# A change to a kernel

A Trainium2 kernel in raw Bass. Each change is traced through the code before it is run; then its result is given, and at the end why.

## The inputs

From the reference program:

~~~python
kernel_name = 'mk_vit_tower_cls_d2_tok_img256_r4_6039fd'
~~~

The reference program's inputs, by name, type and shape:

~~~text
x: float32 [32, 3, 128, 128]
cls_tok: float32 [1, 1, 64]
L0_tok_Wp: float32 [768, 64]
L0_tok_bp: float32 [64]
L0_tok_W1: float32 [2, 64]
L0_tok_b1: float32 [64]
L0_tok_W2: float32 [64, 64]
L0_tok_b2: float32 [64]
L0_attn_Wq: float32 [64, 512]
L0_attn_bq: float32 [512]
L0_attn_Wk: float32 [64, 512]
L0_attn_bk: float32 [512]
L0_attn_Wv: float32 [64, 512]
L0_attn_bv: float32 [512]
L0_attn_Wu: float32 [512, 64]
L0_attn_bu: float32 [64]
L0_ffn_Wr: float32 [64, 8]
L0_ffn_br: float32 [8]
L0_ffn_W1: float32 [8, 64, 64]
L0_ffn_b1: float32 [8, 64]
L0_ffn_g1: float32 [8, 64]
L0_ffn_be1: float32 [8, 64]
L0_ffn_m1: float32 [8, 64]
L0_ffn_v1: float32 [8, 64]
L0_ffn_W2: float32 [8, 64, 64]
L0_ffn_b2: float32 [8, 64]
L0_ffn_g2: float32 [8, 64]
L0_ffn_be2: float32 [8, 64]
L0_ffn_m2: float32 [8, 64]
L0_ffn_v2: float32 [8, 64]
L0_ffn_Wo: float32 [8, 64, 64]
L0_ffn_bo: float32 [8, 64]
L1_attn_p_ri: float32 [64, 2]
L1_attn_q_ri: float32 [64, 2]
L1_attn_lambda_ri: float32 [64, 2]
L1_attn_B_ri: float32 [64, 64, 2]
L1_attn_Ct_ri: float32 [64, 64, 2]
L1_attn_D: float32 [1, 1, 64]
L1_attn_log_step: float32 [64]
L1_ffn_gate_w: float32 [64, 8]
L1_ffn_gate_b: float32 [8]
L1_ffn_w1: float32 [8, 64, 256]
L1_ffn_b1: float32 [8, 256]
L1_ffn_w2: float32 [8, 256, 64]
L1_ffn_b2: float32 [8, 64]
~~~

## The kernel

This version passes the check below. Parts that the changes do not touch are left out, as marked.

~~~python
from contextlib import ExitStack
import numpy as np
import concourse.bass as bass
from concourse import mybir
B, CH, IMG, P = 32, 3, 128, 16
D = 64
NG = IMG // P
NPOS = NG * NG
L = NPOS + 1
KT = CH * P * P // 128
NH = 8
G = 4
GB = B // G
PAIRS = B // 2
NE = 8
EP = NE // 2
F = 256
CAP = -(-5 * B * L // (4 * NE))
SC = -(-CAP // 128)
SP = -(-CAP // SC)
SL = SC * SP
DROP = 1.0e6
LN_EPS, BN_EPS = 1e-5, 1e-3
RSC = 2.0 ** -24
KW = D + L + 1
BCH = [(0, 7), (7, 7), (14, 6), (20, 6), (26, 6)]
# ... lines 27 to 29 left out
ALU = mybir.AluOpType
ACT = mybir.ActivationFunctionType
X = mybir.AxisListType.X
def shape_constants():
    l = np.arange(L)
    tau = np.tan(np.pi * l / L)
    c128 = np.zeros((128, 128 + L + 128), np.float32)
    c128[:, :128] = np.eye(128)
    c128[:, 128:128 + L] = 2.0 * RSC * tau[None]
# ... lines 39 to 46 left out
    chained = np.tile((np.arange(B // 2) > 0) * 1.0, NE)
    first = np.tile(NE - np.arange(NE), B // 2)
    cl = np.concatenate([np.cos(ang) * used, np.sin(ang) * used, tau[:, None], tri], axis=1)
    cr = np.tile(np.concatenate([chained, first]), (L, 1))
    n = np.arange(NPOS)
    xy = np.stack([n // NG / (NG - 1), n % NG / (NG - 1), np.ones(NPOS)])
    sel = np.zeros((NE, EP, 128))
    for e in range(NE):
        sel[e, e // 2, 64 * (e % 2):64 * (e % 2) + 64] = 1.0
    return {"c128": c128, "cl": cl.astype(np.float32), "cr": cr.astype(np.float32), "cxy": xy.astype(np.float32),
            "csel": sel.reshape(NE, EP * 128).astype(np.float32)}
def build(nc, t, out):
    kd = nc.dram_tensor("kernel_windows", (L, D, L), F32, kind="Internal").ap()
    slots = nc.dram_tensor("expert_slots", (NE * SL, D), F32, kind="Internal").ap()
    yslots = nc.dram_tensor("expert_out", (NE * SL, D), F32, kind="Internal").ap()
    ctx = ExitStack()
    with ctx:
        def sb(name, shape, dt=F32):
            return ctx.enter_context(nc.sbuf_tensor(name, shape, dt))
        def sem(name):
            return ctx.enter_context(nc.semaphore(name))
        ps = ctx.enter_context(nc.psum_tensor("ps", [128, 8, 512], F32))
# ... lines 69 to 105 left out
        c128 = sb("c128_sb", [128, 128 + L + 128])
        ident, ttab, cmask = c128[:, 0:128], c128[:, 128:128 + L], c128[:, 128 + L:192 + L]
        ident2 = c128[:, 192 + L:]
        cl = sb("cl_sb", [L, 2 * KW + 1 + L])
# ... lines 110 to 141 left out
        wtmp = sb("wtmp", [128, 2, 32])
        zeros = sb("zeros", [128, 256])
        va, vb = sb("va", [128, 32, 2, 8]), sb("vb", [128, 32, 2, 8])
        ks = rs[0:L, 4864:4864 + 8 * D].rearrange("p (c h) -> p c h", c=8)
# ... lines 146 to 160 left out
        wb = sb("wb", [128, EP, L])
        bow = sb("bow", [L, D])
        gwa = sb("gwa", [L, NE])
        ra = rs[0:L, 0:1536].rearrange("p (a n) -> p a n", a=6)
        ohb = sb("ohb", [L, 256], BF16)
        rb = rs[0:L, 1536:1536 + 12 * B].rearrange("p (a b) -> p a b", a=12)
        ixs, ixg = sb("ixs", [128, PAIRS], U32), sb("ixg", [128, PAIRS], U32)
        crow = sb("crow", [L, 2, B], U32)
        ics, icg, cc = sb("ics", [B, 1], U32), sb("icg", [B, 1], U32), sb("cc", [B, 1])
        cp_ = sb("cp_", [128, PAIRS])
        cl_in, ft_part = sem("cl_in"), sem("ft_part")
        cst_in, tok_in, qkv_in, s4_in, cls_in = (sem(n) for n in ("cst_in", "tok_in", "qkv_in", "s4_in", "cls_in"))
        bn_in, ffn_in, moe_in = sem("bn_in"), sem("ffn_in"), sem("moe_in")
        x_in = [sem(f"x_in{i}") for i in range(2 * CH)]
        wp_in = sem("wp_in")
        w2_zero = sem("w2_zero")
        set_v, set_p = sem("set_v"), sem("set_p")
        wt_done, wt_cp, mn_done, mn_cp = sem("wt_done"), sem("wt_cp"), sem("mn_done"), sem("mn_cp")
        r_done, r_cp, pos_done, pos_cp = sem("r_done"), sem("r_cp"), sem("pos_done"), sem("pos_cp")
        bt_done, bt_cp = sem("bt_done"), sem("bt_cp")
        bn_done, bn_cp, bn_pow, bn_ok = sem("bn_done"), sem("bn_cp"), sem("bn_pow"), sem("bn_ok")
        vstep = sem("vstep")
        g_exp, g_outer, g_shift, g_sq, g_recip, g_prod = (sem(n) for n in (
            "g_exp", "g_outer", "g_shift", "g_sq", "g_recip", "g_prod"))
        g_den, vab_ok, kk_done, kk_cp, at_ok, kx_done, kx_ok = (sem(n) for n in (
            "g_den", "vab_ok", "kk_done", "kk_cp", "at_ok", "kx_done", "kx_ok"))
        kd_out, t_in, t_zero = sem("kd_out"), sem("t_in"), sem("t_zero")
        xr_ok, xt_done, xt_cv, xt_ca = sem("xr_ok"), sem("xt_done"), sem("xt_cv"), sem("xt_ca")
        emb_done, et_cp, lt_done, h0_ok = sem("emb_done"), sem("et_cp"), sem("lt_done"), sem("h0_ok")
        ln_mean, ln_vs, ln_cen, ln_pow, ln_u = (sem(n) for n in ("ln_mean", "ln_vs", "ln_cen", "ln_pow", "ln_u"))
        ut_done, ut_cp = sem("ut_done"), sem("ut_cp")
        z_done, z_cp, v_done, v_cp = sem("z_done"), sem("z_cp"), sem("v_done"), sem("v_cp")
        s_done, msk_ok, mx_ok, sub_ok, exp_ok, sum_ok, rc_ok, p_ok = (sem(n) for n in (
            "s_done", "msk_ok", "mx_ok", "sub_ok", "exp_ok", "sum_ok", "rc_ok", "p_ok"))
        pt_done, pt_cp, pv_done, bu_add, o_add = (sem(n) for n in ("pt_done", "pt_cp", "pv_done", "bu_add", "o_add"))
        ft_ok, lg_done, rt_exp, w_ok, wtt_done, wtt_cp, wb_done, wb_cp, bow_add = (sem(n) for n in (
            "ft_ok", "lg_done", "rt_exp", "w_ok", "wtt_done", "wtt_cp", "wb_done", "wb_cp", "bow_add"))
        l1_done, r1_ok, l2_done, r2_ok, wm_ok, l3_step, y3_cp, yt_done, y_add = (sem(n) for n in (
            "l1_done", "r1_ok", "l2_done", "r2_ok", "wm_ok", "l3_step", "y3_cp", "yt_done", "y_add"))
        cv_done, cv_add, cls_add = sem("cv_done"), sem("cv_add"), sem("cls_add")
        gt_done, gt_sub, gt_exp, oh_ok, pre_done, idx_ok, co_ok = (sem(n) for n in (
            "gt_done", "gt_sub", "gt_exp", "oh_ok", "pre_done", "idx_ok", "co_ok"))
        ixg_ok = sem("ixg_ok")
        z_out, sc_out, xe_one, w1_zero = sem("z_out"), sem("sc_out"), sem("xe_one"), sem("w1_zero")
        xb_in = [sem(f"xb_in{i}") for i in range(4)]
        xe_done, xe_cp, f1_done, f1_ca, f1_cv, f2_done, yb_ok, y_out = (sem(n) for n in (
            "xe_done", "xe_cp", "f1_done", "f1_ca", "f1_cv", "f2_done", "yb_ok", "y_out"))
        yg_in = [sem(f"yg_in{g}") for g in range(G)]
        yc_in, uc_in, hc_in, ic_in, icc_in = sem("yc_in"), sem("uc_in"), sem("hc_in"), sem("ic_in"), sem("icc_in")
        up_ok, hp_ok, fin_ok, o_out = sem("up_ok"), sem("hp_ok"), sem("fin_ok"), sem("o_out")
        def bank(i, n=512, rows=128, at=0):
            return ps[0:rows, i, at:at + n]
        def grp(x, g):
            return x[:, GB * g:GB * g + GB]
        def pairs_of(x, a, g=0, n=B):
            return x[:, GB * g + a:GB * g + n:2]
        def variances(i):
            return i + 1 if i <= 2 * G else i
        def turn_bank(i, q):
            return {2 * G - 2: 4 + q, 2 * G - 1: 5 + 2 * q}.get(i, q)
        def by_scalar(r):
            return r % 2 == 1 or (r >= 4 * CH and r % 4 == 2)
        def patches_moved(r, scalar):
            return sum(by_scalar(i) == scalar for i in range(r + 1))
        def move_patches(eng, r):
            c, k, g = r // 4, (r % 4) // 2, r % 2
            out_ = xt[:, 2 * (c % CH) + k, :, :, 4 * g:4 * g + 4].rearrange("p b y x -> p x (b y)")
            in_ = bank(r % 4).rearrange("p (x n) -> p x n", x=4)
            return eng.copy(out_, in_) if by_scalar(r) else eng.tensor_copy(out_, in_)
        block = ctx.enter_context(nc.Block())
        @block.sync
        def _(sp):
            for c in range(2 * CH):
                src = t["x"][16 * (c // CH):16 * (c // CH) + 16, c % CH].rearrange("b (g y) x -> b g (y x)", g=NG)
                if c >= NX:
                    sp.wait_ge(xr_ok, 2 * (c - NX + 1))
                q = 2048 * (c % NX)
                sp.dma_start(rx[:, q:q + 2048], src).then_inc(x_in[c], 16)
            sp.dma_start(cl[:, :], t["cl"]).then_inc(cl_in, 16)
            for j, name in enumerate(("v1", "g1", "b1", "m1", "be1", "v2", "g2", "b2", "m2", "be2")):
                sp.dma_start(bnr[EP * j:EP * j + EP, :],
                             t["L0_ffn_" + name].rearrange("(p e) h -> p (e h)", e=2)).then_inc(bn_in, 16)
            sp.wait_ge(set_p, N_SET_P)
            for q in range(NE * SC // 4):
                sp.dma_start(slots.rearrange("(p q c) d -> q p (c d)", p=SP, c=4)[q], zeros[0:SP, :]).then_inc(z_out, 16)
            sp.dma_start(wra[0:D, :], t["L0_ffn_Wr"]).then_inc(ffn_in, 16)
            sp.dma_start(wra[D:L, :], t["L0_ffn_br"].unsqueeze(0)).then_inc(ffn_in, 16)
            sp.dma_start(bof[:, :], t["L0_ffn_bo"]).then_inc(ffn_in, 16)
            sp.wait_ge(kk_done, 1)
            sp.dma_start(w1r[0:D, :, :], t["L0_ffn_W1"].rearrange("e d h -> d e h")).then_inc(ffn_in, 16)
            sp.dma_start(wof[:, :, :], t["L0_ffn_Wo"].rearrange("(p e) h d -> (e h) p d", e=2)).then_inc(ffn_in, 16)
            sp.dma_start(csel[:, :], t["csel"]).then_inc(ffn_in, 16)
            sp.wait_ge(w2_zero, 1)
            for q in range(2):
                sp.dma_start(w2f[D * q:D * q + D, :, D * q:D * q + D],
                             t["L0_ffn_W2"].rearrange("(p e) h k -> e h p k", e=2)[q]).then_inc(ffn_in, 16)
            sp.wait_ge(kx_ok, 1)
            windows = bass.AP(kx[:, :].tensor, kx[:, D:D + 1].offset, [kx[:, :].ap[0], [-1, D], [1, D]])
            sp.dma_start(kd[0:D, :, 0:D].rearrange("m h l -> h m l"), windows).then_inc(kd_out, 16)
            sp.dma_start(kd[D:L].rearrange("a h l -> h (a l)"), kx[:, D + 1:KW]).then_inc(kd_out, 16)
            sp.wait_ge(kd_out, 32)
            sp.dma_start(toep[0:D, :, 0:D], kd[0:D, :, 0:D]).then_inc(t_in, 16)
            sp.dma_start(toep[D:L, :, :], kd[D:L]).then_inc(t_in, 16)
            sp.wait_ge(pv_done, PAIRS)
            sp.dma_start(cr, t["cr"]).then_inc(moe_in, 16)
            sp.dma_start(gwa[0:D, :], t["L1_ffn_gate_w"]).then_inc(moe_in, 16)
            sp.dma_start(gwa[D:L, :], t["L1_ffn_gate_b"].unsqueeze(0)).then_inc(moe_in, 16)
            sp.wait_ge(w1_zero, 1)
            sp.dma_start(w1e[0:D, :, :], t["L1_ffn_w1"].rearrange("e d f -> d e f")).then_inc(moe_in, 16)
            sp.dma_start(w1e[D:L, :, :], t["L1_ffn_b1"].unsqueeze(0)).then_inc(moe_in, 16)
            sp.dma_start(w2e[:, :, :, :], t["L1_ffn_w2"].rearrange("e (f p) d -> p e f d", p=128)).then_inc(moe_in, 16)
            sp.dma_start(b2e[:, :, :], t["L1_ffn_b2"].partition_broadcast(128)).then_inc(moe_in, 16)
            sp.wait_ge(ln_u, 4 * G)
            sp.dma_start(uc, uu[D:L, :, :]).then_inc(uc_in, 16)
            sp.dma_start(hc, hh[D:L, :, :]).then_inc(hc_in, 16)
            sp.wait_ge(idx_ok, 5)
            sp.dma_start(ics[:, :], crow[D:L, 0, :]).then_inc(ic_in, 16)
            sp.wait_ge(ixg_ok, 3)
            sp.dma_start(icg[:, :], crow[D:L, 1, :]).then_inc(ic_in, 16)
            sp.wait_ge(co_ok, 1)
            sp.dma_start(cc[:, :], rb[D:L, 10, :]).then_inc(icc_in, 16)
            sp.wait_ge(sc_out, 16 * (PAIRS + 1))
            for q in range(4):
                n = NE // 4
                sp.dma_start(xb[0:SP, SC * n * q:SC * n * (q + 1), :].rearrange("p (e c) d -> p e (c d)", e=n),
                             slots[SL * n * q:SL * n * (q + 1), :].rearrange("(e p c) d -> p e (c d)", e=n, c=SC)[0:SP]
                             ).then_inc(xb_in[q], 16)
            for e in range(NE):
                sp.wait_ge(yb_ok, e + 1)
                sp.dma_start(yslots[SL * e:SL * e + SL, :].rearrange("(p c) d -> p (c d)", c=SC)[0:SP],
                             yb[0:SP, SC * e:SC * e + SC, :].rearrange("p c d -> p (c d)")).then_inc(y_out, 16)
            sp.wait_ge(fin_ok, 1)
            sp.dma_start(out[:, 0, :], hc).then_inc(o_out, 16)
            for c, (p0, n) in enumerate(OCH):
                sp.wait_ge(fin_ok, c + 2)
                for a in range(2):
                    sp.dma_start(out[2 * p0 + a:2 * (p0 + n):2, 1:L, :].rearrange("b l d -> l b d"),
                                 hp[D * a:D * a + D, p0:p0 + n, :]).then_inc(o_out, 16)
            sp.wait_ge(o_out, 16 * 9)
        @block.gpsimd
        def _(po):
            po.dma_start(cxy[:, :], t["cxy"]).then_inc(tok_in, 16)
            po.dma_start(w1t[0:2, :], t["L0_tok_W1"]).then_inc(tok_in, 16)
            po.dma_start(w1t[2:3, :], t["L0_tok_b1"].unsqueeze(0)).then_inc(tok_in, 16)
            po.dma_start(w2t[0:D, :], t["L0_tok_W2"]).then_inc(tok_in, 16)
            po.dma_start(w2t[D:L, :], t["L0_tok_b2"].unsqueeze(0)).then_inc(tok_in, 16)
            po.dma_start(bpt[:, :], t["L0_tok_bp"].unsqueeze(0)).then_inc(tok_in, 16)
            for n, (tile, value) in enumerate(((ones[:, :], 1.0), (rr[D:L, :], 1.0), (expo[:, :], -0.5),
                                (mm_[:, :, :], 0.0), (nn_[:, :, :, :], 0.0), (ut[D:128, :, :], 0.0),
                                (ut[D:L, :, :], 1.0), (zeros[:, :], 0.0),
                                (va[:, :, :, :], 0.0), (vb[:, :, :, :], 0.0))):
                po.memset(tile, value).then_inc(set_p, 1)
                po.wait_ge(set_p, n + 1)
            po.dma_start(hh[D:L, :, :], t["cls_tok"].rearrange("a b d -> (a b) d").broadcast_to([B, D]).unsqueeze(0)
                         ).then_inc(cls_in, 16)
            po.dma_start(bub[:, :], t["L0_attn_bu"].partition_broadcast(L)).then_inc(cls_in, 16)
            for r, name in ((lam, "lambda"), (pri, "p"), (qri, "q")):
                for q in range(2):
                    po.dma_start(r[D * q:D * q + D, :], t[f"L1_attn_{name}_ri"]).then_inc(s4_in, 16)
            for q in range(2):
                po.dma_start(lsb[D * q:D * q + D, :],
                             t["L1_attn_log_step"][32 * q:32 * q + 32].partition_broadcast(D)).then_inc(s4_in, 16)
            for q, name in enumerate(("B", "Ct")):
                po.dma_start(bct[:, q], t[f"L1_attn_{name}_ri"].rearrange("(a h) n r -> h a n r", a=2)).then_inc(s4_in, 16)
            po.dma_start(dcol[:, :], t["L1_attn_D"].rearrange("a b h -> (a b h)").unsqueeze(1)).then_inc(s4_in, 16)
            def centre(i):
                po.wait_ge(ln_mean, i + 1)
                g = i % G
                if i >= 3 * G:
                    po.wait_ge(cv_done, 4)
                elif i >= G:
                    po.wait_ge(ut_done, 2 * (i - G) + 2)
                po.tensor_tensor(grp(uu, g), grp(hh, g), lmean[:, GB * i:GB * i + GB, :].broadcast_to([L, GB, D]),
                                 ALU.subtract).then_inc(ln_cen, 1)
            def root(i, n):
                po.wait_ge(ln_vs, variances(i))
                v = slice(GB * i, GB * (i + n))
                po.tensor_tensor(lrs[:, v, 0], lvs[:, v, 0], expo[0:L, 0:GB * n], ALU.pow).then_inc(ln_pow, 1)
            def norm(p):
                po.wait_ge(rc_ok, p + 1)
                if p >= 2:
                    po.wait_ge(pt_done, p - 1)
                po.tensor_tensor(pp[p % 2].rearrange("p (h j) -> p h j", h=NH),
                                 sx[p % 3].rearrange("p (h j) -> p h j", h=NH),
                                 rc[:, p % 3].unsqueeze(2).broadcast_to([128, NH, 64]), ALU.mult).then_inc(p_ok, 1)
            def bias_u(g):
                po.wait_ge(ln_cen, g + 1)
                po.wait_ge(cls_in, 32)
                po.tensor_tensor(grp(hh, g), grp(hh, g), bub[:, :].unsqueeze(1).broadcast_to([L, GB, D]),
                                 ALU.add).then_inc(bu_add, 1)
# ... lines 351 to 362 left out
                    po.wait_ge(kk_done, 1)
                    po.memset(w2f[:, :, :], 0.0).then_inc(w2_zero, 1)
                    po.wait_ge(w2_zero, 1)
                    po.memset(w1r[D:128, :, :], 0.0).then_inc(w2_zero, 1)
                    po.wait_ge(w2_zero, 2)
                if p < PAIRS:
                    norm(p)
                if 1 <= p <= 8:
                    po.wait_ge(g_recip, p)
                    v = slice(4 * (p - 1), 4 * p)
                    po.tensor_tensor(g_winv[:, v], g_w[:, v], g_inv[:, v], ALU.mult).then_inc(g_prod, 1)
                if p == 8:
                    po.wait_ge(bn_cp, 3)
                    for i in range(2):
                        po.tensor_tensor(bna[:, 2 * i, :], bn[:, 5 * i, :], expo[:, 0:EP], ALU.pow).then_inc(bn_pow, 1)
                if p in CENTRE2:
                    centre(G + CENTRE2.index(p))
                    root(G + CENTRE2.index(p), 1)
            po.wait_ge(wb_cp, 2)
            for g in range(G):
                po.wait_ge(ln_cen, G + g + 1)
                po.tensor_tensor(grp(hh, g), grp(hh, g), bow[:, :].unsqueeze(1).broadcast_to([L, GB, D]),
                                 ALU.add).then_inc(bow_add, 1)
            po.wait_ge(bow_add, G)
            po.memset(xe[D:128, :, :], 0.0).then_inc(xe_one, 1)
            po.wait_ge(xe_one, 1)
            po.memset(xe[D:L, :, :], 1.0).then_inc(xe_one, 1)
            po.wait_ge(xe_one, 2)
            po.memset(w1e[D:128, :, :], 0.0).then_inc(w1_zero, 1)
            po.wait_ge(w1_zero, 1)
            for i, n in ((2 * G, 2), *((j, 1) for j in range(2 * G + 2, 4 * G))):
                if i not in (3 * G - 1, 3 * G + 1):
                    centre(i)
                if n == 2:
                    centre(i + 1)
                root(i, n)
            po.wait_ge(z_out, 16 * NE * SC // 4)
            for c in range(PAIRS):
                if c % (PAIRS // 2) == 0:
                    po.wait_ge(up_ok, G * (2 * c // PAIRS + 1))
                    po.wait_ge(idx_ok, 4 * c // PAIRS + 2)
                po.indirect_dma_start(out=slots, out_offset=bass.IndirectOffsetOnAxis(ap=ixs[:, c:c + 1], axis=0),
                                      in_=up[:, c, :], in_offset=None, bounds_check=NE * SL - 1,
                                      oob_is_err=False).then_inc(sc_out, 16)
            po.wait_ge(uc_in, 16)
            po.wait_ge(ic_in, 32)
            po.indirect_dma_start(out=slots, out_offset=bass.IndirectOffsetOnAxis(ap=ics[:, :], axis=0),
                                  in_=uc, in_offset=None, bounds_check=NE * SL - 1,
                                  oob_is_err=False).then_inc(sc_out, 16)
            po.wait_ge(y_out, 16 * NE)
            po.indirect_dma_start(out=yc, out_offset=None, in_=yslots,
                                  in_offset=bass.IndirectOffsetOnAxis(ap=icg[:, :], axis=0),
                                  bounds_check=NE * SL - 1, oob_is_err=False).then_inc(yc_in, 16)
            for c in range(PAIRS):
                po.indirect_dma_start(out=yg[:, c, :], out_offset=None, in_=yslots,
                                      in_offset=bass.IndirectOffsetOnAxis(ap=ixg[:, c:c + 1], axis=0),
                                      bounds_check=NE * SL - 1, oob_is_err=False).then_inc(yg_in[max(i for i in range(4) if OCH[i][0] <= c)], 16)
        @block.scalar
        def _(sc):
            sc.dma_start(c128[:, :], t["c128"]).then_inc(cst_in, 16)
            sc.dma_start(wp[:, :, :], t["L0_tok_Wp"].rearrange("(k p) d -> p k d", p=128)).then_inc(wp_in, 16)
            for w, n in zip(wqkv, "qkv"):
                sc.dma_start(w[0:D, :], t[f"L0_attn_W{n}"]).then_inc(qkv_in, 16)
                sc.dma_start(w[D:L, :], t[f"L0_attn_b{n}"].unsqueeze(0)).then_inc(qkv_in, 16)
            sc.dma_start(wu[:, :, :], t["L0_attn_Wu"].rearrange("(h e) d -> e h d", h=NH)).then_inc(qkv_in, 16)
            def patches(c):
                for r in range(4 * c, 4 * c + 4):
                    if by_scalar(r):
                        sc.wait_ge(xt_done, r + 1)
                        move_patches(sc, r).then_inc(xt_ca, 1)
            def embedded(a):
                sc.wait_ge(emb_done, a + 1)
                sc.copy(et[:, a, :], bank(4)).then_inc(et_cp, 1)
            def turned(i, attention):
                for q in range(2):
                    sc.wait_ge(ut_done, 2 * i + q + 1)
                    if i == 0 and q == 0:
                        sc.wait_ge(set_p, N_SET_P)
                    b0 = GB * (i % G) + 4 * q
                    src = bank(turn_bank(i, q), 4 * L, D).rearrange("p (b l) -> p b l", b=4)
                    if attention:
                        sc.copy(ut[0:D, b0:b0 + 4, 1:L], src[:, :, 0:D])
                        sc.copy(ut[0:D, b0:b0 + 4, 0:1], src[:, :, D:L]).then_inc(ut_cp, 1)
                    else:
                        sc.copy(ut[0:D, b0:b0 + 4, :], src).then_inc(ut_cp, 1)
            def keys(g, h):
                sc.wait_ge(z_done, NH * g + h + 1)
                sc.copy(zz[g][:, :, h, :], bank(h % 2).rearrange("p (b j) -> p b j", b=GB)).then_inc(z_cp, 1)
            def values(g, q):
                sc.wait_ge(v_done, 4 * g + q + 1)
                b0 = GB * g + 2 * q
                sc.copy(vv[:, b0:b0 + 2].rearrange("p b h d -> p (b h d)"), bank(2)).then_inc(v_cp, 1)
            def expo_(p):
                sc.wait_ge(sub_ok, p + 1)
                sc.activation(sx[p % 3], sx[p % 3], ACT.Exp, scale=float(D) ** -0.5).then_inc(exp_ok, 1)
            def ptcopy(p):
                sc.wait_ge(pt_done, p + 1)
                if p >= 2:
                    sc.wait_ge(pv_done, p - 1)
                sc.copy(pt[p % 2], bank(5)).then_inc(pt_cp, 1)
            def relu1(k):
                sc.wait_ge(l1_done, k + 1)
                if k >= 2:
                    sc.wait_ge(l2_done, k - 1)
                if k == 0:
                    sc.wait_ge(bn_ok, 2)
                    sc.wait_ge(pv_done, 12)
                n = BCH[k // EP][1] * L
                sc.activation(h1[k % 2][:, 0:n], bank(k % 2, n), ACT.Relu, bias=bna[:, 1, k % EP:k % EP + 1],
                              scale=bna[:, 0, k % EP:k % EP + 1]).then_inc(r1_ok, 1)
            def relu2(k):
                sc.wait_ge(l2_done, k + 1)
                if k == 4:
                    sc.wait_ge(pv_done, PAIRS)
                if k >= 8:
                    sc.wait_ge(wm_ok, k - 7)
                n = BCH[k // EP][1] * L
                sc.activation(h2[k % 8][:, 0:n], bank(2 + k % 2, n), ACT.Relu, bias=bna[:, 3, k % EP:k % EP + 1],
                              scale=bna[:, 2, k % EP:k % EP + 1]).then_inc(r2_ok, 1)
            def mixed(c):
                sc.wait_ge(l3_step, 2 * (c + 1))
                if c >= 2:
                    sc.wait_ge(yt_done, c - 1)
                n = BCH[c][1] * L
                sc.copy(y3[c % 2][:, 0:n], bank(4 + c % 2, n)).then_inc(y3_cp, 1)
            steps = EP * len(BCH)
            def experts(k):
                if k < steps:
                    relu1(k)
                if 1 <= k <= steps:
                    relu2(k - 1)
                if k in (2, 5):
                    turned(2 * G - (2 if k == 2 else 1), False)
                if k == 7:
                    sc.wait_ge(rt_exp, 1)
                    sc.activation(rt[:, 8:16], bank(6, NE, L), ACT.Exp, bias=rt[:, 0:1],
                                  accum_out=rt[:, 1:2]).then_inc(rt_exp, 1)
                if k in STEP3[1::2]:
                    mixed(STEP3[1::2].index(k))
# ... lines 502 to 513 left out
            sc.activation(g_inv, g_w, ACT.Square).then_inc(g_sq, 1)
            turned(0, True)
            for q in range(4):
                keys(0, 2 * q)
                keys(0, 2 * q + 1)
                values(0, q)
            for p in range(PAIRS + 2):
                g, r = p // 4 + 1, p % 4
                prep = g < G
                if prep and r == 0:
                    turned(g, True)
                if prep:
                    keys(g, 2 * r)
# ... lines 527 to 535 left out
                if p in TURN2:
                    turned(G + TURN2.index(p), False)
            for k in range(2, STEP3[-1] + 1):
                experts(k)
# ... lines 540 to 545 left out
            def gate_exp(s):
                sc.wait_ge(gt_sub, s + 1)
                e_ = ra[:, 0, 128 * s:128 * s + 128]
                sc.activation(e_, e_, ACT.Exp).then_inc(gt_exp, 1)
            def rows(g):
                for a in range(2):
                    sc.copy(up[D * a:D * a + D, 4 * g:4 * g + 4, :],
                            pairs_of(uu[0:D], a, g, GB)).then_inc(up_ok, 1)
            turned(2 * G, False)
            rows(0)
            turned(2 * G + 1, False)
            rows(1)
            gate_exp(0)
            for g in (2, 3):
                turned(2 * G + g, False)
            for g in (2, 3):
                rows(g)
            gate_exp(1)
            for a in range(2):
                sc.copy(hp[D * a:D * a + D, :, :], pairs_of(hh[0:D], a)).then_inc(hp_ok, 1)
            sc.wait_ge(xe_one, 2)
            for e in range(NE + 1):
                if e < NE:
# ... lines 569 to 576 left out
        def _(ve):
            steps = [0]
            def chain(ins):
                ins.then_inc(vstep, 1)
                steps[0] += 1
                ve.wait_ge(vstep, steps[0])
            def mean(i):
                g = i % G
                v = slice(GB * i, GB * i + GB)
                for b in range(GB):
                    m = ve.bn_stats(bst[:, i, b, :], hh[:, GB * g + b, :])
                chain(m)
                chain(ve.tensor_tensor(lsum[:, v, :], bst[:, i, :, 1:3], bst[:, i, :, 4:6], ALU.add))
                ve.tensor_scalar(lmean[:, v, 0], lsum[:, v, 0], 0.5, None, ALU.mult).then_inc(ln_mean, 1)
            def var(i, n=1):
                v = slice(GB * i, GB * (i + n))
                half_mean = bst[:, i:i + n, :, :].rearrange("p i b s -> p (i b) s")
                chain(ve.tensor_tensor(ldif[:, v, 0], half_mean[:, :, 1], half_mean[:, :, 4], ALU.subtract))
                chain(ve.scalar_tensor_tensor(lsqd[:, v, 0], ldif[:, v, 0], D / 4.0, ldif[:, v, 0], ALU.mult, ALU.mult))
                chain(ve.tensor_tensor(lsqd[:, v, 0], lsqd[:, v, 0], lsum[:, v, 1], ALU.add))
                ve.tensor_scalar(lvs[:, v, 0], lsqd[:, v, 0], 1.0 / D, LN_EPS, ALU.mult, ALU.add).then_inc(ln_vs, 1)
            def own_centre(i):
                ve.tensor_tensor(grp(uu, i % G), grp(hh, i % G),
                                 lmean[:, GB * i:GB * i + GB, :].broadcast_to([L, GB, D]),
                                 ALU.subtract).then_inc(ln_cen, 1)
            def scale(i):
                ve.wait_ge(ln_pow, variances(i))
                ve.wait_ge(ln_cen, i + 1)
                ve.tensor_tensor(grp(uu, i % G), grp(uu, i % G),
                                 lrs[:, GB * i:GB * i + GB, :].broadcast_to([L, GB, D]), ALU.mult).then_inc(ln_u, 1)
            def rearranged(c):
                ve.wait_ge(x_in[c], 16)
                if c >= 2:
                    ve.wait_ge(xt_done, 4 * (c - 1))
                for k in range(2):
                    ve.tensor_copy(xr[c % 2][:, k].rearrange("p g (y x) -> p g y x", y=8),
                                   ximg[:, c % NX, 8 * k:8 * k + 8, :].rearrange("p y (g x) -> p g y x", g=NG)
                                   ).then_inc(xr_ok, 1)
            def patches(c):
                for r in range(4 * c, 4 * c + 4):
                    if not by_scalar(r):
                        ve.wait_ge(xt_done, r + 1)
                        move_patches(ve, r).then_inc(xt_cv, 1)
            def tokens(g):
                ve.wait_ge(lt_done, g + 1)
                if g == 0:
                    ve.wait_ge(pos_cp, 1)
                    ve.wait_ge(cls_in, 32)
                ve.tensor_tensor(grp(hh[0:NPOS], g), bank(5 - g % 2, 512, NPOS).rearrange("p (b d) -> p b d", b=GB),
                                 posb[:, :].unsqueeze(1).broadcast_to([NPOS, GB, D]), ALU.add).then_inc(h0_ok, 1)
                ve.wait_ge(h0_ok, g + 1)
# ... lines 628 to 713 left out
            def by_head(x):
                return x.rearrange("p (h j) -> p h j", h=NH)
            def rowmax(p):
                ve.wait_ge(s_done, p + 1)
                if p >= 3:
                    ve.wait_ge(p_ok, p - 2)
                ve.tensor_tensor(by_head(sx[p % 3]), by_head(bank(3 + p % 2)),
                                 cmask.unsqueeze(1).broadcast_to([128, NH, 64]), ALU.add).then_inc(msk_ok, 1)
                ve.wait_ge(msk_ok, p + 1)
                ve.tensor_reduce(mx[:, p % 3], by_head(sx[p % 3]), X, ALU.max).then_inc(mx_ok, 1)
                ve.wait_ge(mx_ok, p + 1)
                ve.tensor_tensor(by_head(sx[p % 3]), by_head(sx[p % 3]),
                                 mx[:, p % 3].unsqueeze(2).broadcast_to([128, NH, 64]), ALU.subtract).then_inc(sub_ok, 1)
            def rowsum(p):
                ve.wait_ge(exp_ok, p + 1)
                ve.tensor_reduce(mx[:, p % 3], by_head(sx[p % 3]), X, ALU.add).then_inc(sum_ok, 1)
                ve.wait_ge(sum_ok, p + 1)
                ve.reciprocal(rc[:, p % 3], mx[:, p % 3]).then_inc(rc_ok, 1)
            def attended(g):
                ve.wait_ge(pv_done, 4 * (g + 1))
                ve.wait_ge(bu_add, g + 1)
                for a in range(2):
                    h = pairs_of(hh[0:NPOS], a, g, GB)
                    ve.tensor_tensor(h, h, ps[D * a:D * a + D, 7, 0:256].rearrange("p (b d) -> p b d", d=D),
                                     ALU.add).then_inc(o_add, 1)
                ve.wait_ge(o_add, 2 * g + 2)
            def feature(g):
                ve.wait_ge(ut_cp, 2 * (G + g) + 2)
                ve.tensor_reduce(fpart[:, :, g], grp(ut[0:L], g).rearrange("p b l -> p l b"), X, ALU.add).then_inc(ft_part, 1)
            def batch_norm(part):
                if part == 0:
# ... lines 745 to 747 left out
                    for i in range(2):
                        ve.tensor_scalar(bn[:, 5 * i], bn[:, 5 * i], BN_EPS, None, ALU.add).then_inc(bn_cp, 1)
                else:
                    ve.wait_ge(bn_pow, 2)
                    for i in range(2):
# ... lines 753 to 758 left out
            def tt(dst, x, y, op):
                chain(ve.tensor_tensor(dst, x, y, op))
            def at_roots(part):
# ... lines 762 to 777 left out
                elif part == 1:
# ... lines 779 to 785 left out
                    tt(a_[6], a_[6], a_[4], ALU.mult)
                else:
                    tt(a_[5], k_[0], a_[5], ALU.subtract)
                    tt(a_[6], k_[1], a_[6], ALU.subtract)
# ... lines 790 to 823 left out
            ve.wait_ge(lg_done, 1)
            ve.tensor_reduce(rt[:, 0:1], bank(6, NE, L), X, ALU.max, negate=True).then_inc(rt_exp, 1)
            ve.wait_ge(rt_exp, 2)
            chain(ve.reciprocal(rt[:, 2:3], rt[:, 1:2]))
# ... lines 828 to 833 left out
            def weigh(k):
                ve.wait_ge(r2_ok, k + 1)
                if k >= 4:
                    ve.wait_ge(l3_step, (k - 4) // 2 + 1)
                if k == 0:
                    ve.wait_ge(wb_cp, 2)
                nb = BCH[k // EP][1]
                ve.tensor_tensor(h2w[k % 4][:, 0:nb * L].rearrange("p (b l) -> p b l", b=nb),
                                 h2[k % 8][:, 0:nb * L].rearrange("p (b l) -> p b l", b=nb),
                                 wb[:, k % EP].unsqueeze(1).broadcast_to([128, nb, L]), ALU.mult).then_inc(wm_ok, 1)
            def fed(c):
                b0, nb = BCH[c]
                ve.wait_ge(yt_done, c + 1)
                if c == 0:
                    ve.wait_ge(bow_add, G)
                ve.tensor_tensor(hh[:, b0:b0 + nb], hh[:, b0:b0 + nb],
                                 bank(6 + c % 2, nb * D, L).rearrange("p (b d) -> p b d", b=nb),
                                 ALU.add).then_inc(y_add, 1)
                ve.wait_ge(y_add, c + 1)
            for k in range(EP * len(BCH) + 4):
                if k < EP * len(BCH):
                    weigh(k)
                if k == 2:
# ... lines 857 to 898 left out
            HB = B // 2
            def be(x):
                return x.rearrange("p (b e) -> p b e", e=NE)
            def eb(x):
                return x.rearrange("p (e b) -> p b e", b=HB)
            def over(x):
                return x.unsqueeze(2).broadcast_to([L, HB, NE])
# ... lines 906 to 971 left out
            def guarded(h, y, probability, ok, r1, r2):
                chain(ve.tensor_tensor(y, y, probability, ALU.mult))
                chain(ve.tensor_scalar(ok, y, 0.0, 0.0, ALU.mult, ALU.is_equal))
                chain(ve.tensor_scalar(r1, y, 0.0, 1.0e4, ALU.is_gt, ALU.mult))
                chain(ve.tensor_scalar(r2, y, 0.0, -1.0e4, ALU.is_lt, ALU.mult))
                chain(ve.tensor_tensor(r1, r1, r2, ALU.add))
                chain(ve.copy_predicated(r1, ok, y))
                ve.tensor_tensor(h, h, r1, ALU.add).then_inc(fin_ok, 1)
# ... lines 980 to 991 left out
        def _(pe):
            def turn_patches(c):
                for k in range(2):
                    pe.wait_ge(xr_ok, 2 * c + k + 1)
                    for g in range(2):
                        r = 4 * c + 2 * k + g
                        if r >= 4:
                            pe.wait_ge(xt_ca if by_scalar(r - 4) else xt_cv, patches_moved(r - 4, by_scalar(r - 4)))
                        for x in range(4):
                            m = pe.transpose(bank(r % 4, 128, 128, 128 * x), xr[c % 2][:, k, 4 * g + x, :], ident)
                        m.then_inc(xt_done, 1)
            def embed(a):
                pe.wait_ge(xt_cv, patches_moved(12 * a + 11, False))
                pe.wait_ge(xt_ca, patches_moved(12 * a + 11, True))
                if a:
                    pe.wait_ge(h0_ok, 2)
                for k in range(KT):
                    for q in range(2):
                        m = pe.matmul(ps[D * q:D * q + D, 4, :], wp[:, k, :],
                                      xt[:, k, GB * q:GB * q + GB].rearrange("p b y x -> p (b y x)"),
                                      start=(k == 0), stop=(k == KT - 1))
                m.then_inc(emb_done, 1)
            def turn_tokens(g):
                pe.wait_ge(et_cp, g // 2 + 1)
                if g >= 2:
                    pe.wait_ge(h0_ok, g - 1)
                q = D * (g % 2)
                for b in range(GB):
                    m = pe.transpose(bank(5 - g % 2, D, NPOS, D * b), et[q:q + D, g // 2, NPOS * b:NPOS * b + NPOS],
                                     ident[q:q + D, q:q + D])
                m.then_inc(lt_done, 1)
            def turn_norm(i):
                pe.wait_ge(ln_u, i + 1)
                for q in range(2):
                    for j in range(4):
                        m = pe.transpose(bank(turn_bank(i, q), L, D, L * j), uu[:, GB * (i % G) + 4 * q + j, :],
                                         ident[0:L, 0:L])
                    m.then_inc(ut_done, 1)
            def keys(g, h):
                if h >= 2:
                    pe.wait_ge(z_cp, NH * g + h - 1)
                else:
                    pe.wait_ge(ut_cp, 2 * g + 2)
                pe.matmul(bank(h % 2), mm_[:, h, :], grp(ut, g)[:, :, 0:D],
                          start=True, stop=True).then_inc(z_done, 1)
            def values(g, q):
                if 4 * g + q >= 1:
                    pe.wait_ge(v_cp, 4 * g + q)
                for b in range(2):
                    for a in range(2):
                        m = pe.matmul(ps[D * a:D * a + D, 2, 256 * b:256 * b + 256],
                                      ut[:, GB * g + 2 * q + b, 0:D],
                                      nn_[:, a].rearrange("p h d -> p (h d)"), start=True, stop=True)
                m.then_inc(v_done, 1)
            pe.wait_ge(cst_in, 16)
# ... lines 1047 to 1052 left out
            pe.wait_ge(set_p, 2)
            pe.matmul(bank(6, NPOS, D), w1t[:, :], cxy[:, :], start=True, stop=True).then_inc(r_done, 1)
            pe.wait_ge(r_cp, 1)
            pe.matmul(bank(7, D, NPOS), rr[:, :], w2t[:, :], start=True, stop=False)
            pe.matmul(bank(7, D, NPOS), ones[:, :], bpt[:, :], start=False, stop=True).then_inc(pos_done, 1)
            for g in range(2):
                turn_tokens(g)
# ... lines 1060 to 1062 left out
            pe.wait_ge(pos_cp, 1)
            pe.wait_ge(xt_cv, patches_moved(23, False))
            pe.wait_ge(xt_ca, patches_moved(23, True))
            for i in range(6):
                for j in range(4):
                    h = 4 * (i % 2) + j
                    m = pe.transpose(bank(WTB[i], L, D, L * j), wqkv[i // 2][:, D * h:D * h + D], ident[0:L, 0:L])
                m.then_inc(wt_done, 1)
            pe.wait_ge(s4_in, 16 * N_S4)
            pe.wait_ge(h0_ok, 1)
            for i in range(4):
                m = pe.transpose(bank(5, 32, 128, 32 * i),
                                 bct[:, i // 2, :, :, i % 2].rearrange("p a n -> p (a n)"), ident[0:32, 0:32])
            m.then_inc(bt_done, 1)
            embed(1)
            pe.wait_ge(wt_cp, 6)
            for h in range(NH):
                m = pe.matmul(bank(6 + h // 4, L, L, L * (h % 4)), wt[1][:, h, :], wt[0][:, h, :], start=True, stop=True)
                if h % 4 == 3:
                    m.then_inc(mn_done, 1)
            for h in range(NH):
                m = pe.matmul(bank(2, D, L, D * h), wt[2][:, h, :], wu[:, h, :], start=True, stop=True)
            m.then_inc(mn_done, 1)
            turn_norm(0)
# ... lines 1087 to 1094 left out
            def scores(p):
                if p == 0:
                    pe.wait_ge(h0_ok, G)
                if p >= 2:
                    pe.wait_ge(msk_ok, p - 1)
                pe.wait_ge(z_cp, NH * (p // 4) + NH)
                for a in range(2):
                    b = 2 * p + a
                    m = pe.matmul(ps[D * a:D * a + D, 3 + p % 2, :], ut[:, b, 1:L],
                                  zz[b // GB][:, b % GB].rearrange("p h j -> p (h j)"), start=True, stop=True)
                m.then_inc(s_done, 1)
            def turn_probs(p):
                pe.wait_ge(p_ok, p + 1)
                if p >= 1:
                    pe.wait_ge(pt_cp, p)
                for j in range(4):
                    m = pe.transpose(bank(5, 128, 128, 128 * j), pp[p % 2][:, 128 * j:128 * j + 128], ident)
                m.then_inc(pt_done, 1)
            def attend(p):
                pe.wait_ge(pt_cp, p + 1)
                pe.wait_ge(v_cp, p + 1)
                if p % 4 == 0 and p:
                    pe.wait_ge(o_add, p // 2)
                for j in range(4):
                    for a in range(2):
                        m = pe.matmul(ps[D * a:D * a + D, 7, D * (p % 4):D * (p % 4) + D],
                                      pt[p % 2][:, 128 * j + D * a:128 * j + D * a + D],
                                      vv[:, 2 * p + a, j, :], start=(j == 0), stop=(j == 3))
                m.then_inc(pv_done, 1)
            def layer1(k):
                if k >= 2:
                    pe.wait_ge(r1_ok, k - 1)
                b0, nb = BCH[k // EP]
                a = k % EP
                pe.wait_ge(ut_cp, 2 * G + (b0 + nb - 1) // 4 + 1)
                pe.matmul(bank(k % 2, nb * L), w1r[:, 2 * a:2 * a + 2, :].rearrange("p e h -> p (e h)"),
                          ut[:, b0:b0 + nb].rearrange("p b l -> p (b l)"), start=True, stop=True).then_inc(l1_done, 1)
            def layer2(k):
                pe.wait_ge(r1_ok, k + 1)
                if k == 0:
                    pe.wait_ge(v_cp, 4 * G)
                    pe.wait_ge(msk_ok, PAIRS - 1)
                if k >= 2:
                    pe.wait_ge(r2_ok, k - 1)
                n = BCH[k // EP][1] * L
                pe.matmul(bank(2 + k % 2, n), w2f[:, k % EP, :], h1[k % 2][:, 0:n],
                          start=True, stop=True).then_inc(l2_done, 1)
            def layer3(k):
                pe.wait_ge(wm_ok, k + 1)
                c, a = k // EP, k % EP
                if a == 1 and c >= 2:
                    pe.wait_ge(y3_cp, c - 1)
                n = BCH[c][1] * L
                for q in range(2):
                    m = pe.matmul(ps[D * q:D * q + D, 4 + c % 2, 0:n], wof[:, a - 1 + q, :],
                                  h2w[(k - 1 + q) % 4][:, 0:n], start=(a == 1), stop=(a == EP - 1))
                m.then_inc(l3_step, 1)
            def turn_mixed(c):
                pe.wait_ge(y3_cp, c + 1)
                if c >= 2:
                    pe.wait_ge(y_add, c - 1)
                if c < 2:
                    pe.wait_ge((kx_ok, wb_cp)[c], c + 1)
                for b in range(BCH[c][1]):
                    m = pe.matmul(bank(6 + c % 2, D, L, D * b), y3[c % 2][:, L * b:L * b + L], ident2,
                                  start=True, stop=True)
                m.then_inc(yt_done, 1)
            def experts(k):
                if k < EP * len(BCH):
                    layer1(k)
                if 1 <= k <= EP * len(BCH):
                    layer2(k - 1)
                if k == 2:
                    turn_norm(2 * G - 2)
                if k == 5:
                    pe.wait_ge(o_add, 2 * G)
                    pe.wait_ge(ut_cp, 4 * G - 2)
                    turn_norm(2 * G - 1)
                if k == 7:
                    pe.wait_ge(ft_ok, 1)
                    pe.wait_ge(kk_cp, 1)
                    pe.matmul(bank(6, NE, L), feat[:, :], wra[:, :], start=True, stop=True).then_inc(lg_done, 1)
                if k == 8:
                    pe.wait_ge(w_ok, 1)
                    pe.transpose(bank(6, L, NE), rt[:, 16:24], ident[0:L, 0:L]).then_inc(wtt_done, 1)
                    pe.wait_ge(wtt_cp, 1)
                    for a in range(EP):
                        pe.matmul(bank(7, L, 128, L * a), csel[:, 128 * a:128 * a + 128], wtt[:, :], start=True, stop=True)
                    pe.matmul(bank(7, D, L, EP * L), wtt[:, :], bof[:, :], start=True, stop=True).then_inc(wb_done, 1)
                if k == 9:
                    pe.wait_ge(at_ok, 1)
                    pe.wait_ge(wtt_cp, 1)
                    pe.matmul(bank(6, KW, D), kt_[:, 8, :], cosx, start=True, stop=False)
                    pe.matmul(bank(6, KW, D), kt_[:, 9, :], sinx, start=False, stop=True).then_inc(kx_done, 1)
                if k in STEP3:
                    layer3(2 * STEP3.index(k) + 1)
                if k - 1 in STEP3[1::2]:
                    turn_mixed(STEP3[1::2].index(k - 1))
            for p in range(PAIRS + 2):
# ... lines 1194 to 1199 left out
                    scores(p)
                if prep:
                    keys(g, 2 * r)
                if p == PAIRS:
                    pe.wait_ge(bn_ok, 2)
                    pe.wait_ge(ffn_in, 16 * N_FFN)
                    pe.wait_ge(w2_zero, 2)
                    pe.wait_ge(ut_cp, 2 * (G + 2))
                if p >= PAIRS:
                    experts(p - PAIRS)
                if p >= 2:
                    turn_probs(p - 2)
                if prep:
                    keys(g, 2 * r + 1)
                    values(g, r)
                if p == 1:
                    pe.wait_ge(bn_in, 160)
                    pe.transpose(bank(6, 40), bnr[:, :], ident[0:40, 0:40]).then_inc(bn_done, 1)
                if 11 <= p < 14:
                    if p == 11:
                        pe.wait_ge(vab_ok, 6)
                        pe.wait_ge(g_prod, 8)
                        pe.wait_ge(bn_cp, 1)
                    for h in range(11 * (p - 11), min(32, 11 * (p - 10))):
                        pe.matmul(bank(6, 16, L, 16 * h), g_inv[:, h, :], va[:, h].rearrange("p a c -> p (a c)"),
                                  start=True, stop=False)
                        m = pe.matmul(bank(6, 16, L, 16 * h), g_winv[:, h, :], vb[:, h].rearrange("p a c -> p (a c)"),
                                      start=False, stop=True)
                    if p == 13:
                        m.then_inc(kk_done, 1)
                if p >= 2:
                    attend(p - 2)
                if p in TURN2:
                    i = TURN2.index(p)
                    if i == 0:
                        pe.wait_ge(z_cp, NH * G)
                    else:
                        pe.wait_ge(ut_cp, 2 * (G + i))
                    turn_norm(G + i)
            pe.wait_ge(msk_ok, PAIRS)
            pe.wait_ge(pt_cp, PAIRS)
            for k in range(2, STEP3[-1] + 2):
                experts(k)
            pe.wait_ge(ln_u, 3 * G)
            pe.wait_ge(t_in, 32)
            pe.wait_ge(t_zero, 1)
            pe.wait_ge(r2_ok, EP * len(BCH))
            for q in range(4):
                for j in range(8):
                    for a in range(2):
                        h = 16 * q + 8 * a + j
                        m = pe.matmul(ps[D * a:D * a + D, q, B * j:B * j + B], toep[:, h, 0:NPOS], uu[:, :, h],
                                      start=True, stop=True)
                m.then_inc(cv_done, 1)
            pe.wait_ge(cv_add, 8)
            pe.wait_ge(y_add, len(BCH))
            pe.wait_ge(moe_in, 16 * 7)
            def turn_last(g):
                if g:
                    pe.wait_ge(ut_cp, 2 * (2 * G + g))
                pe.wait_ge(ln_u, 3 * G + g + 1)
                for q in range(2):
                    for j in range(4):
                        m = pe.transpose(bank(q, L, D, L * j), uu[:, GB * g + 4 * q + j, :], ident[0:L, 0:L])
                    m.then_inc(ut_done, 1)
            def gate(g):
                pe.wait_ge(ut_cp, 2 * (2 * G + g) + 2)
                for b in range(GB):
                    m = pe.matmul(bank(6 + g // 2, NE, L, NE * (GB * (g % 2) + b)), ut[0:L, GB * g + b, :], gwa[:, :],
                                  start=True, stop=True)
                if g % 2:
                    m.then_inc(gt_done, 1)
            def queue(s):
                pe.wait_ge(oh_ok, s + 1)
                hot = ohb[:, 128 * s:128 * s + 128]
                pe.matmul(bank(2 + 2 * s, 128, L), tribf[:, :], hot, start=True, stop=True).then_inc(pre_done, 1)
                pe.matmul(bank(3 + 2 * s, 128, L), onebf[:, :], hot, start=True, stop=True).then_inc(pre_done, 1)
            pe.wait_ge(set_v, 2)
            for g in range(G):
                turn_last(g)
                if g == G - 1:
                    queue(0)
                gate(g)
            queue(1)
            pe.wait_ge(idx_ok, 5)
            pe.wait_ge(co_ok, 1)
            def turn_slots(e):
                pe.wait_ge(xb_in[e // (NE // 4)], 16)
                if e >= 2:
                    pe.wait_ge(xe_cp, e - 1)
                for c in range(SC):
                    m = pe.transpose(bank(e % 2, SP, D, SP * c), xb[0:SP, SC * e + c, :], ident[0:SP, 0:SP])
                m.then_inc(xe_done, 1)
            def up_(e):
                pe.wait_ge(xe_cp, e + 1)
                for f in range(2):
                    if e:
                        pe.wait_ge(f1_cv if f else f1_ca, e)
                    pe.matmul(bank(2 + f, SL), w1e[:, e, 128 * f:128 * f + 128], xe[:, e, :],
                              start=True, stop=True).then_inc(f1_done, 1)
            def down(e):
                pe.wait_ge(f1_ca, e + 1)
                pe.wait_ge(f1_cv, e + 1)
                if e >= 2:
                    pe.wait_ge(yb_ok, e - 1)
                for c in range(SC):
                    for f in range(2):
                        m = pe.matmul(bank(4 + e % 2, D, SP, D * c), hm[e % 2][:, f, SP * c:SP * c + SP],
                                      w2e[:, e, f, :], start=(f == 0), stop=(f == 1))
                m.then_inc(f2_done, 1)
            for e in range(NE + 2):
                if e < NE:
                    turn_slots(e)
                if 1 <= e <= NE:
                    up_(e - 1)
                if e >= 2:
                    down(e - 2)
WTB = (0, 1, 2, 3, 6, 7)
STEP3 = (10, 11, 13, 14, 15, 17, 18, 20, 21, 22)
OCH = ((0, 5), (5, 5), (10, 4), (14, 2))
CENTRE2 = (5, 9, 15, 17)
TURN2 = (13, 14)
NX = 5
N_S4, N_FFN, N_SET_P = 11, 8, 10
_INS = ["x", "cls_tok", "L0_tok_Wp", "L0_tok_bp", "L0_tok_W1", "L0_tok_b1", "L0_tok_W2", "L0_tok_b2",
        "L0_attn_Wq", "L0_attn_bq", "L0_attn_Wk", "L0_attn_bk", "L0_attn_Wv", "L0_attn_bv", "L0_attn_Wu",
        "L0_attn_bu", "L0_ffn_Wr", "L0_ffn_br", "L0_ffn_W1", "L0_ffn_b1", "L0_ffn_g1", "L0_ffn_be1",
        "L0_ffn_m1", "L0_ffn_v1", "L0_ffn_W2", "L0_ffn_b2", "L0_ffn_g2", "L0_ffn_be2", "L0_ffn_m2",
        "L0_ffn_v2", "L0_ffn_Wo", "L0_ffn_bo", "L1_attn_p_ri", "L1_attn_q_ri", "L1_attn_lambda_ri",
        "L1_attn_B_ri", "L1_attn_Ct_ri", "L1_attn_D", "L1_attn_log_step", "L1_ffn_gate_w",
        "L1_ffn_gate_b", "L1_ffn_w1", "L1_ffn_b1", "L1_ffn_w2", "L1_ffn_b2"]
def kernel(**inputs):
    import concourse.bacc as bacc
    from concourse.bass_utils import run_bass_kernel_spmd
    nc = bacc.Bacc("TRN2", target_bir_lowering=False, num_devices=1)
    arrays, tensors = {}, {}
    for name in _INS:
# ... lines 1337 to 1339 left out
    for key, a in arrays.items():
        tensors[key[3:]] = nc.dram_tensor(key, a.shape, mybir.dt.from_np(a.dtype), kind="ExternalInput").ap()
    out = nc.dram_tensor("out", (B, L, D), F32, kind="ExternalOutput").ap()
# ... lines 1343 to 1346 left out
~~~

## The check

Each version is built for the chip and then run in the instruction-level simulator with its race detector on. The run must end, and the outputs must be finite and agree with the reference within bounds. A version can fail by a data race, a semaphore race, a deadlock, NaN or inf, wrong values, a read of memory that it has not written, or a refusal by the build. The simulator fills memory that was never written with NaN and refuses most reads of bytes that still belong to an earlier tile.

## Change 1, to the kernel above

~~~diff
--- before.py
+++ after.py
@@ -1240,10 +1240,14 @@
             pe.wait_ge(pt_cp, PAIRS)
             for k in range(2, STEP3[-1] + 2):
                 experts(k)
+            def keep_warm(b, n):
+                for _ in range(n):
+                    pe.matmul(bank(b, 256), ident, zeros[:, :], start=True, stop=True)
+            pe.wait_ge(r2_ok, EP * len(BCH))
+            keep_warm(2, 7)
             pe.wait_ge(ln_u, 3 * G)
             pe.wait_ge(t_in, 32)
             pe.wait_ge(t_zero, 1)
-            pe.wait_ge(r2_ok, EP * len(BCH))
             for q in range(4):
                 for j in range(8):
                     for a in range(2):
@@ -1283,6 +1287,8 @@
             queue(1)
             pe.wait_ge(idx_ok, 5)
             pe.wait_ge(co_ok, 1)
+            pe.wait_ge(sc_out, 16 * (PAIRS - 3))
+            keep_warm(0, 5)
             def turn_slots(e):
                 pe.wait_ge(xb_in[e // (NE // 4)], 16)
                 if e >= 2:
~~~

### Trace

1. Hunk one defines `keep_warm(b, n)`: n matmuls from `ident` and `zeros` into columns 0 to 255 of PSUM bank b. It moves `pe.wait_ge(r2_ok, EP * len(BCH))` ahead of the `ln_u`, `t_in` and `t_zero` waits, and issues seven matmuls into bank 2. Hunk two adds `pe.wait_ge(sc_out, 16 * (PAIRS - 3))` before `turn_slots` is defined, then five matmuls into bank 0.

2. Operands. `ident` is `c128[:, 0:128]`, fp32, K = 128 and M = 128; `zeros` is `[128, 256]`, fp32. The output is 128 rows by 256 fp32, or 1 KiB, within one 2 KiB bank. Both inputs are in SBUF and start at partition 0, so the shapes are legal.

3. Are the bytes of `zeros` written before PE reads them? Its memset is the eighth in Pool's list and takes `set_p` to 8. Scalar's `turned(0, True)` waits `set_p >= N_SET_P`, which is 10, before raising `ut_cp`. PE waits on `ut_cp` long before `keep_warm`. The only other printed user is SP's DMA, which reads it. PE waited `cst_in` for `ident`. Both reads are ordered.

4. Bank 2 at the first call. `layer2(k)` writes bank 2 + k % 2 and `relu2(k)` reads it. There are 4 * 5 = 20 steps, so bank 2 is last filled at k = 18 and bank 3 at k = 19. `r2_ok >= 20` covers both reads. The `values` copies from bank 2 finished under `v_cp >= 16`, awaited in `layer2(0)`. The later convolution at q = 2 writes bank 2 from PE itself, where the Trainium skill says matmuls complete in program order, and uses `start=True`. No conflict appears.

5. Can the moved wait hang? `experts` runs to k = 23 before it. `layer2(19)` goes out at k = 20, and Scalar's `relu2(19)` needs `l2_done` 20 and `wm_ok` 12, whose `layer3` steps are also issued already. The wait depends on no later PE instruction, so it ends.

6. Bank 0 at the second call. `turn_last(3)` fills banks 0 and 1; `gate(3)` waits `ut_cp >= 2 * 11 + 2 = 24`, after both copies. The queue matmuls use banks 2 to 5 and the gate banks 6 and 7. Convolution reads of bank 0 closed under `cv_add >= 8`. `turn_slots(0)` then overwrites bank 0 from PE, and its reader waits `xe_done`. The zeros are never consumed.

7. Can `sc_out >= 208` be reached? The first eight scatters need `up_ok` 4 and `idx_ok` 2, the next eight `up_ok` 8 and `idx_ok` 4. PE has issued `queue(1)` and already passed `idx_ok >= 5`; `rows` depends on no later PE work. Sixteen scatters give 256, so no cycle of waits arises.

8. Which increments meet 208? `sc_out` receives +16 from sixteen `up` scatters and one `uc` scatter, total 272. Inside `for c in range(PAIRS)` Pool waits on no completion of an earlier scatter; all eight of a half may be in flight, and c = 8 to 15 also go out together. The threshold is 13 of the increments.

9. Is the thirteenth increment a fixed one? Scatter 13 (c = 13) may finish while c = 12 is still writing, so sets with different members reach 208. The `uc` scatter can join too. Under the Trainium skill, DMAs on one queue are not ordered in completion, and two in flight on one semaphore let a count pass before an earlier one has landed. Issue order on Pool therefore does not settle it.

10. Do other printed waits have this form? SP waits `sc_out >= 16 * (PAIRS + 1)` = 272, the whole total, which only all increments meet. `ffn_in` 128, `moe_in` 112, `bn_in` 160, `kd_out` 32 and `y_out` 128 are totals as well. `x_in`, `xb_in` and `yg_in` are split per consumer. The added 208 is a partial count over unordered DMAs.

11. Does harmless data excuse it? PE reads nothing scattered there; `turn_slots` keeps its own `xb_in` wait. Values would therefore stay right, yet the wait itself can still be met by different increments, which a semaphore check looks for.

12. Ranking: banks, operands and progress close. The partial wait on `sc_out` remains the sole fault, present whichever schedule occurs, and the forecast is a semaphore race.

Verdict before the run: it fails with a semaphore race (chance of passing: 20 in 100).

### Result

The version failed with a semaphore race.

~~~text
SemaphoreRace: PE (I-3286) waits for semaphore $213 sc_out >= 208, which can be met by Pool (I-362) (incremented it to 16), Pool (I-365) (incremented it to 32), Pool (I-368) (incremented it to 48), Pool (I-371) (incremented it to 64), Pool (I-374) (incremented it to 80), Pool (I-377) (incremented it to 96), Pool (I-380) (incremented it to 112), Pool (I-383) (incremented it to 128), Pool (I-388) (incremented it to 144), Pool (I-391) (incremented it to 160), Pool (I-394) (incremented it to 176), Pool (I-397) (incremented it to 192), Pool (I-400) (incremented it to 208) and also by Pool (I-374) (incremented it to 80), Pool (I-377) (incremented it to 96), Pool (I-380) (incremented it to 112), Pool (I-383) (incremented it to 128), Pool (I-388) (incremented it to 144), Pool (I-391) (incremented it to 160), Pool (I-394) (incremented it to 176), Pool (I-397) (incremented it to 192), Pool (I-400)
~~~

## Trying a fix

Step 9 found this fault: `sc_out >= 208` takes 13 of 17 increments. The message's first set is I-362 to I-400; its second starts at I-374, omits I-362, I-365 and I-368, and is cut after I-400. Waiting for all 17, 272, leaves one set.

~~~diff
--- before.py
+++ after.py
@@ -1288,5 +1288,5 @@
             pe.wait_ge(idx_ok, 5)
             pe.wait_ge(co_ok, 1)
-            pe.wait_ge(sc_out, 16 * (PAIRS - 3))
+            pe.wait_ge(sc_out, 16 * (PAIRS + 1))
             keep_warm(0, 5)
             def turn_slots(e):
~~~

The total of 272 needs the sixteen `up` scatters and the `uc` scatter, so no other set of increments can meet it. SP already waits for this total before the `xb_in` loads that `turn_slots(0)` needs, so no new cycle of waits arises. Both `keep_warm` calls remain. The remaining risk is an access to bank 0, bank 2 or `zeros` in a left-out line; the printed waits order the printed readers, so it weighs little. Chance of passing: 93 in 100.

The patched version passed the check.

The run confirms that with the full total the check passes and both `keep_warm` calls stay; the patched version was not run on a chip. The patch cures the fault but adds order: the five matmuls now follow the `uc` scatter and the last `up` scatters too, so their overlap is given up. The try's "omits I-362, I-365 and I-368" leaves one out: I-371 is absent as well.

## Why change 1 failed

Among DMA increments of 16 each, as on `sc_out`, one that a wait did not count races when it is ordered neither after the wait nor after the increments counted; the message shows the checker applying this. Before the change, SP's wait for the whole total was the one printed wait on `sc_out`, and a total leaves nothing uncounted.

On a chip the early count would change only when `keep_warm` starts: its matmuls read `ident` and `zeros`, and `turn_slots` still waits `xb_in`, behind SP's wait for every scatter. Only the checker objects; not run on a chip.

The trace in hindsight. The forecast was right. Step 8 decided it by counting seventeen increments against a threshold of thirteen; step 9 added that completion is unordered.

The message bears out steps 8 and 9 and the closing claim of step 11. The bank checks of steps 4 and 6 get support from the patched version, which passed with all twelve matmuls kept, though the five into bank 0 start later there.

To carry over. When an added wait uses a partial count of a semaphore that several DMAs in flight increment, check whether a different set of completions could reach that count. Waiting for the total is safe but later; a wait for one early DMA takes its own semaphore, unless every other increment that the waiting engine has not already waited for is ordered after that DMA's increment or after the wait.
